# A change to a kernel

A Trainium2 kernel in raw Bass. Each change is traced through the code before it is run; then its result is given, and at the end why.

## The inputs

The reference program's inputs, by name, type and shape:

~~~text
L0_attn_x: float32 [16, 256, 128]
L0_attn_Wq: float32 [128, 128]
L0_attn_Wk: float32 [128, 128]
L0_attn_Wv: float32 [128, 128]
L0_attn_Wo: float32 [128, 128]
L0_ffn_Wr: float32 [8, 128]
L0_ffn_A: float32 [8, 64, 128]
L0_ffn_Bw: float32 [8, 128, 64]
L1_attn_Wq: float32 [128, 128]
L1_attn_Wk: float32 [128, 128]
L1_attn_Wv: float32 [128, 256]
L1_attn_Wg: float32 [128, 256]
L1_attn_Wo: float32 [256, 128]
L1_attn_gn_weight: float32 [64]
L1_ffn_Wqkv: float32 [6, 128, 3072]
L1_ffn_q_scale: float32 [6, 64]
L1_ffn_k_scale: float32 [6, 64]
L1_ffn_Wo: float32 [6, 1024, 128]
L1_ffn_ln_g: float32 [6, 128]
L1_ffn_ln_b: float32 [6, 128]
L1_ffn_W1: float32 [6, 128, 682]
L1_ffn_b1: float32 [6, 682]
L1_ffn_W2: float32 [6, 341, 128]
L1_ffn_b2: float32 [6, 128]
~~~

## The kernel

This version passes the check below. Parts that the changes do not touch are left out, as marked.

~~~python
from contextlib import ExitStack
import numpy as np
import concourse.bass as bass
from concourse import mybir
F32 = mybir.dt.float32
ALU = mybir.AluOpType
ACT = mybir.ActivationFunctionType
AX = mybir.AxisListType.X
P = 128
B, T, D = 16, 256, 128
PAD = 40
TILES = T // P
NEG = -1e30
# ... lines 14 to 17 left out
PER = CH // T
AH, AD = 16, 8
A_SCALE = 1.0 / float(np.sqrt(np.float32(AD)))
E, R = 8, 64
EC = E * R // P
RH, RK, RV = 4, 32, 64
DEPTH, WH, WD, WIN = 6, 16, 64, 32
INNER = WH * WD
HALF = 8
STEPS = TILES * (WH // HALF)
NPAIR = HALF // 2
NWIN = P // WIN
# ... lines 30 to 33 left out
a_xcopy a_proj a_vproj a_qmasked a_ktaken a_vtaken a_scored a_masked a_maxed a_biased a_exped a_turned a_taken
a_summed a_totalled a_odone a_oturned a_otaken a_wo_done a_added
e_gated e_mixed e_made e_applied e_added
# ... lines 37 to 45 stand in the diff
    return count + 1
def scoped(phase):
    def run(nc, sem, *args):
        with ExitStack() as stack:
            phase(nc, sem, lambda name, shape: stack.enter_context(nc.sbuf_tensor(name, shape, F32)), *args)
    return run
def program(nc, h, out):
    def sb(name, shape):
        return nc.alloc_sbuf_tensor(name, shape, F32)
    sems = {}
    def sem(name):
        if name not in sems:
            sems[name] = nc.alloc_semaphore(name)
        return sems[name]
    xT = sb("xT", [P, B + 1, PAD + T])
    ident = sb("ident", [P, P])
    mean_w = sb("mean_w", [P, P])
    half_mean = [sb(f"half_mean{i}", [P, P]) for i in range(2)]
    norm = sb("norm", [P, B * T])
    logv = sb("logv", [P, B * T])
    eps_col = sb("eps_col", [P, 1])
    banks = nc.alloc_psum_tensor("banks", [P, 8, 512], F32)
# ... lines 68 to 77 left out
    r_wv = sb("r_wv", [P, RH * RV])
    r_wg = sb("r_wg", [P, RH * RV])
    r_wo = sb("r_wo", [P, 2, P])
# ... lines 81 to 92 stand in the diff
    loaded = sem("loaded")
    n_loads = [0]
    with nc.Block() as block:
        @block.sync
        def _(sp):
            def load(dst, src):
                sp.dma_start(dst, src).then_inc(loaded, 16)
                n_loads[0] += 1
            for b in range(0, B, 4):
                load(xT[:, b:b + 4, PAD:], h["x"][:, b:b + 4, :])
            for dst, name in ((ident, "ident"), (a_w, "a_w"), (a_hm, "a_hm"), (a_mask, "a_mask"),
                              (e_wr, "e_wr"), (e_a, "e_a"), (e_b, "e_b"), (e_spread, "e_spread"),
                              (r_w, "r_w"), (r_wv, "r_wv"), (r_wg, "r_wg"), (r_wo, "r_wo"),
                              (r_tab, "r_tab"), (r_hm, "r_hm"), (r_decay, "r_decay"), (w_base, "w_base"),
                              (w_mask, "w_mask")):
# ... lines 108 to 114 stand in the diff
        @block.vector
        def _(dve):
            nc.vector.memset(xT[:, :, 0:PAD], 0.0)
            nc.vector.memset(xT[:, B, PAD:], 0.0)
            nc.vector.memset(mean_w[:], 1.0 / D)
# ... lines 120 to 123 left out
    layer_norm(nc, sem, 0, False, xT, norm, logv, mean_w, half_mean, eps_col, banks, None)
    head_attention(nc, sem, xT, norm, banks, ident, a_w, a_hm, a_mask)
    layer_norm(nc, sem, 1, False, xT, norm, logv, mean_w, half_mean, eps_col, banks, None)
    experts(nc, sem, xT, norm, banks, ident, e_wr, e_a, e_b, e_spread, e_before)
    layer_norm(nc, sem, 2, False, xT, norm, logv, mean_w, half_mean, eps_col, banks, None)
    retention(nc, sem, xT, norm, logv, banks, ident, eps_col, r_w, r_wv, r_wg, r_wo, r_gn, r_tab, r_decay, r_hm)
    layer_norm(nc, sem, 3, False, xT, norm, logv, mean_w, half_mean, eps_col, banks, None)
    kept = sb("kept", [P, B, T])
    moved = sem("moved")
    with nc.Block() as block:
        @block.vector
        def _(dve):
            for b in range(0, B, PER):
                nc.vector.tensor_copy(kept[:, b:b + PER, :], xT[:, b:b + PER, PAD:PAD + T]).then_inc(moved, 1)
        @block.scalar
        def _(act):
            for b in range(0, B, PER):
                act.wait_ge(moved, b // PER + 1)
# ... lines 142 to 151 stand in the diff
        @block.vector
        def _(dve):
            for b in range(0, B, PER):
                nc.vector.tensor_tensor(kept[:, b:b + PER, :], kept[:, b:b + PER, :], xT[:, b:b + PER, PAD:PAD + T],
                                        ALU.add).then_inc(summed, 1)
        @block.sync
        def _(sp):
            for b in range(0, B, PER):
                sp.wait_ge(summed, b // PER + 1)
                sp.dma_start(out[:, b:b + PER, :], kept[:, b:b + PER, :]).then_inc(stored, 16)
            sp.wait_ge(stored, 16 * (B // PER))
def layer_norm(nc, sem, turn, mlp, xT, norm, logv, mean_w, half_mean, eps_col, banks, col, prefetch=None):
    mean_in, centred = sem("ln_mean"), sem("ln_centred")
    squared, var_in, logged = sem("ln_squared"), sem("ln_var"), sem("ln_logged")
    inverse, scaled = sem("ln_inverse"), sem("ln_scaled")
# ... lines 167 to 169 left out
    def chunk(buf, c):
        return buf[:, c * CH:(c + 1) * CH]
    def of(buf):
        return buf.rearrange("p (b t) -> p b t", b=PER)
    def stream(c, rows, back):
        return xT[rows, c * PER:(c + 1) * PER, PAD - back:PAD - back + T]
    with nc.Block() as block:
# ... lines 177 to 216 left out
        def _(act):
# ... lines 218 to 223 left out
            if mlp:
                for c in range(NCH // 2):
                    act.wait_ge(scaled, passed(done + c + 1))
                    nc.scalar.activation(chunk(norm, c), chunk(norm, c), ACT.Identity, bias=col[:, 1:2],
                                         scale=col[:, 0:1])
@scoped
def head_attention(nc, sem, sb, xT, norm, banks, ident, w, head_mask, mask):
    xa = sb("a_x", [P, T])
    q = sb("a_q", [P, T])
    kT = sb("a_kT", [P, T])
# ... lines 234 to 238 left out
    mx = sb("a_max", [P, 2, 8])
    bias = sb("a_bias", [P, 2, 8])
# ... lines 241 to 243 left out
    oT = sb("a_oT", [P, T])
    xcopy, proj, vproj = sem("a_xcopy"), sem("a_proj"), sem("a_vproj")
    qmasked, ktaken, vtaken = sem("a_qmasked"), sem("a_ktaken"), sem("a_vtaken")
    scored, masked, maxed, biased = sem("a_scored"), sem("a_masked"), sem("a_maxed"), sem("a_biased")
    exped, turned, taken, summed = sem("a_exped"), sem("a_turned"), sem("a_taken"), sem("a_summed")
    totalled, odone, oturned, otaken = sem("a_totalled"), sem("a_odone"), sem("a_oturned"), sem("a_otaken")
    wo_done, added = sem("a_wo_done"), sem("a_added")
    def part(buf, tile):
        lo = 0 if tile == 0 else 4 * P
# ... lines 253 to 269 left out
                pool.sem_inc(sem("gate"), 1)
# ... lines 271 to 321 left out
            def values(b, r):
                n = b * 4 + r
                if r == 0:
                    pe.wait_ge(odone, passed(b))
                    pe.wait_ge(vtaken, passed(b + 1))
                pe.wait_ge(taken, passed(n * 2 + 2))
                pt = probsT[r % 2]
                for s in range(4):
                    hd = 4 * r + s
                    cols = slice(hd * AD, (hd + 1) * AD)
                    nc.tensor.matmul(banks[:, 1, hd * AD:(hd + 1) * AD], pt[:, s, :], v[:, 0, cols],
                                     start=True, stop=True)
                    for k in range(2):
                        last = nc.tensor.matmul(banks[:, 1, P + hd * AD:P + (hd + 1) * AD],
                                                pt[:, 4 + 2 * s + k, :], v[:, k, cols],
                                                start=(k == 0), stop=(k == 1))
                last.then_inc(summed, 1)
# ... lines 339 to 398 left out
            def add(b):
                dve.wait_ge(wo_done, passed(b + 1))
                rows = xT[:, bass.ds(b, 1), PAD:PAD + T].rearrange("p b t -> p (b t)")
                nc.vector.tensor_tensor(rows, rows, banks[:, 0, T:2 * T], ALU.add).then_inc(added, 1)
# ... lines 403 to 468 left out
    lg = sb("e_lg", [B, E])
# ... lines 470 to 474 left out
    tot = sb("e_tot", [B, 1])
# ... lines 476 to 481 left out
    gated, mixed, made, applied, added = (sem("e_gated"), sem("e_mixed"), sem("e_made"), sem("e_applied"),
                                          sem("e_added"))
# ... lines 484 to 558 left out
def retention(nc, sem, sb, xT, norm, spare, banks, ident, eps_col, w, wv, wg, wo, gn, tab, decay, head_mask):
# ... lines 560 to 568 left out
    ss = sb("r_ss", [P, TILES * RH])
    rs = sb("r_rs", [P, TILES * RH])
    power = sb("r_power", [P, TILES * RH])
    oT = sb("r_oT", [P, 2, T])
    xcopy, qk, vg, qktaken, rotated = sem("r_xcopy"), sem("r_qk"), sem("r_vg"), sem("r_qktaken"), sem("r_rotated")
    vgtaken, scored, decayed, summed = sem("r_vgtaken"), sem("r_scored"), sem("r_decayed"), sem("r_summed")
    squared, sums, ssum, inv = sem("r_squared"), sem("r_sums"), sem("r_ssum"), sem("r_inv")
    weighted, scaled = sem("r_weighted"), sem("r_scaled")
    gated, turned, took, wo_done, added = sem("r_gated"), sem("r_turned"), sem("r_took"), sem("r_wo"), sem("r_added")
    ready, kmasked = sem("r_ready"), sem("r_kmasked")
# ... lines 579 to 586 left out
    with nc.Block() as block:
# ... lines 588 to 594 left out
                    pool.sem_inc(sem("gate"), 1)
# ... lines 596 to 606 left out
        def _(pe):
            def iteration(i, k, live):
# ... lines 609 to 626 left out
                if live(1):
# ... lines 628 to 631 left out
                    for hd in range(RH):
                        cols = slice(hd * RV, (hd + 1) * RV)
# ... lines 634 to 673 left out
        def _(dve):
            def iteration(i, k, live):
# ... lines 676 to 697 left out
                if live(0):
# ... lines 699 to 702 left out
                    nc.vector.tensor_tensor(att[:, :, 2, :], banks[:, 6, :].rearrange("p (h q) -> p h q", q=P),
                                            decay[:, :, 0:P], ALU.mult).then_inc(decayed, 1)
                if live(1):
                    dve.wait_ge(inv, passed(i))
                    dve.wait_ge(weighted, passed(i))
                    nc.vector.tensor_tensor(o[:], o[:], rs[:].unsqueeze(2).broadcast_to([P, TILES * RH, RV]),
                                            ALU.mult).then_inc(scaled, 1)
                    dve.wait_ge(scaled, passed(i))
                    nc.vector.tensor_tensor(o[:].rearrange("p h d -> p (h d)"), o[:].rearrange("p h d -> p (h d)"),
                                            g[1 - k][:].rearrange("p t n -> p (t n)"), ALU.mult).then_inc(gated, 1)
                if live(2):
                    dve.wait_ge(wo_done, passed(i - 1))
                    rows = xT[:, bass.ds(i - 2, 1), PAD:PAD + T].rearrange("p b t -> p (b t)")
                    nc.vector.tensor_tensor(rows, rows, banks[:, 3, 0:T], ALU.add).then_inc(added, 1)
            pipeline(dve, iteration)
        @block.scalar
        def _(act):
            def iteration(i, k, live):
# ... lines 721 to 732 left out
                        .then_inc(squared, 1)
                if live(2):
                    act.wait_ge(turned, passed(i - 1))
# ... lines 736 to 770 stand in the diff
        for j in range(STEPS):
            one(j, 0, lambda lag: lag <= j)
        with eng.Fori(1, B) as seq:
            for j in range(STEPS):
# ... lines 775 to 780 stand in the diff
            for dst, name in ((m_w1, "m_w1"), (m_w2, "m_w2"), (m_col, "m_col")):
                sp.dma_start(dst[:], h[name][bass.ds(layer, 1)].squeeze(0)).then_inc(S["mlp_weights"], 16)
            sp.wait_ge(S["mlp_weights"], layer * 48 + 48)
# ... lines 784 to 951 stand in the diff
                    dve.wait_ge(S["sums"], passed(n(0)))
# ... lines 953 to 1036 stand in the diff
def gated_mlp(nc, sem, sb, layer, xT, norm, banks, w1, w2, col):
    gel = [sb(f"m_gel{m}", [MC, CH]) for m in range(MG)]
    hid = [[sb(f"m_hid{k}{m}", [MC, CH]) for m in range(MG)] for k in range(2)]
    up, gelued, made = sem("m_up"), sem("m_gelued"), sem("m_made")
    down, residual, weights = sem("m_down"), sem("m_residual"), sem("w_weights")
    done = layer * NCH
    def b1(m, vg):
        return col[0:MC, 3 + 2 * m + vg:4 + 2 * m + vg]
# ... lines 1045 to 1051 stand in the diff
            def w_up(c, m, first=False):
                if not first:
                    pe.wait_ge(made, passed((done + c - 1) * MG + m + 1))
                for vg in range(2):
                    last = nc.tensor.matmul(banks[0:MC, 2 * m + vg, :], w1[:, 2 * m + vg, :],
                                            norm[:, bass.ds(c * CH, CH)], start=True, stop=True)
                last.then_inc(up, 1)
            def w_down(c, k, m):
                if m == 0:
                    pe.wait_ge(residual, passed(done + c - k))
# ... lines 1062 to 1093 left out
        def _(dve):
# ... lines 1095 to 1099 left out
            def add(c, k):
                dve.wait_ge(down, passed(done + c + 1))
                rows = xT[:, bass.ds(c * PER, PER), PAD:PAD + T]
                nc.vector.scalar_tensor_tensor(out=rows, in0=banks[:, 6 + k, :].rearrange("p (b t) -> p b t", b=PER),
                                               scalar=col[:, 2:3], in1=rows, op0=ALU.add, op1=ALU.add)\
                    .then_inc(residual, 1)
# ... lines 1106 to 1113 left out
def arranged(x, **w):
# ... lines 1115 to 1136 left out
    cos, sin = np.tile(np.cos(ang), (2 * RH, 1)), np.tile(np.concatenate([-np.sin(ang), np.sin(ang)]), (RH, 1))
    both = np.stack([cos, sin], 1)
# ... lines 1139 to 1141 left out
    rel = np.arange(T)[None] - p[:, None]
    t["r_decay"] = np.where(rel[:, None] >= 0, gamma[None, :, None] ** np.maximum(rel, 0)[:, None], 0).astype(f)
    half = np.arange(0, WD, 2, dtype=f)
    freq = (f(1) / f(10000) ** (half / f(WD))).astype(f)
    pos = np.arange(T, dtype=f)
    ang = (pos[:, None] * freq[None]).astype(f)
# ... lines 1148 to 1161 stand in the diff
        m = m.reshape(*m.shape[:-1], 2, MLP)
        m = np.concatenate([m, np.zeros((*m.shape[:-1], MG * MC - MLP), m.dtype)], -1)
        return np.moveaxis(m.reshape(*m.shape[:-1], MG, MC), -2, -3).reshape(*m.shape[:-2], 2 * MG, MC)
# ... lines 1165 to 1183 left out
~~~

## The check

Each version is built for the chip and then run in the instruction-level simulator with its race detector on. The run must end, and the outputs must be finite and agree with the reference within bounds. A version can fail by a data race, a semaphore race, a deadlock, NaN or inf, wrong values, a read of memory that it has not written, or a refusal by the build. The simulator fills memory that was never written with NaN and refuses most reads of bytes that still belong to an earlier tile.

## Change 1, to the kernel above

~~~diff
--- before.py
+++ after.py
@@ -37,9 +37,10 @@
 r_xcopy r_qk r_vg r_qktaken r_rotated r_vgtaken r_scored r_decayed r_summed r_squared r_sums r_ssum r_inv
 r_weighted r_scaled r_kmasked
 r_gated r_turned r_took r_wo r_added r_ready
-w_shifted0 w_shifted1 w_qk w_q_squared w_k_squared w_k_rotated w_q_rotated w_sums w_guarded w_added w_rnorm
-w_normed w_turned w_k_turned w_q_turned w_v_made w_v_taken w_scored w_masked w_maxed w_biased w_exped
-w_inverse w_p_turned w_p_taken w_valued w_divided w_o_turned w_o_taken w_projected w_residual w_ready w_tabled
+w_shifted0 w_shifted1 w_fused w_fused_taken w_qk w_q_squared w_k_squared w_k_rotated w_q_rotated w_sums w_guarded
+w_logged w_rnorm w_added w_normed w_turned w_q_turned w_k_turned w_u_made w_u_taken w_edged w_scored w_masked w_maxed
+w_centred w_exped w_totalled w_inverse w_weighted w_p_turned w_p_taken w_valued w_y_taken w_y_turned w_residual
+w_ready w_tabled
 m_up m_gelued m_made m_down m_residual
 """.split()
 def passed(count):
@@ -81,12 +82,13 @@
     r_gn = sb("r_gn", [P, RV])
     r_tab = sb("r_tab", [P, 2, 2, T])
     r_decay = sb("r_decay", [P, RH, T])
-    w_qkv = sb("w_qkv", [P, 3 * INNER])
+    w_qk = sb("w_qk", [P, 2 * INNER])
+    w_v = sb("w_v", [P, WH // 2, P])
     w_o = sb("w_o", [P, WH // 2, P])
     w_base = sb("w_base", [P, 2 * TILES, 2 * WD])
     w_scl = sb("w_scl", [P, 2 * WD])
     w_tab = sb("w_tab", [P, 2 * TILES, 2 * WD])
-    w_mask = sb("w_mask", [P, TILES, 2 * WIN])
+    w_mask = sb("w_mask", [P, TILES, 2, P])
     m_w1 = sb("m_w1", [P, 2 * MG, MC])
     m_w2 = sb("m_w2", [MC, MG, P])
     m_col = sb("m_col", [P, 3 + 2 * MG])
@@ -108,7 +110,7 @@
                 load(dst[:], h[name])
             load(e_before[:], h["e_before"].partition_broadcast(B))
             load(r_gn[:], h["r_gn"].partition_broadcast(P))
-            load_window_weights(sp, sem("w_weights"), h, 0, w_qkv, w_o, w_scl)
+            load_window_weights(sp, sem("w_weights"), h, 0, w_qk, w_v, w_o, w_scl)
             for name in COUNTED:
                 sp.sem_inc(sem(name), 1)
             sp.wait_ge(loaded, 16 * n_loads[0])
@@ -142,10 +144,10 @@
                 nc.scalar.activation(xT[:, b:b + PER, PAD:PAD + T],
                                      norm[:, b * T:(b + PER) * T].rearrange("p (b t) -> p b t", b=PER), ACT.Copy)
     with nc.Fori(0, DEPTH) as layer:
-        window_attention(nc, sem, layer, h, xT, norm, logv, banks, ident, w_qkv, w_o, w_base, w_scl, w_tab,
+        window_attention(nc, sem, layer, h, xT, norm, logv, banks, ident, w_qk, w_v, w_o, w_base, w_scl, w_tab,
                          w_mask, m_w1, m_w2, m_col)
         layer_norm(nc, sem, layer + 4, True, xT, norm, logv, mean_w, half_mean, eps_col, banks, m_col,
-                   lambda sp: load_window_weights(sp, sem("w_weights"), h, (layer + 1) % DEPTH, w_qkv, w_o, w_scl))
+                   lambda sp: load_window_weights(sp, sem("w_weights"), h, (layer + 1) % DEPTH, w_qk, w_v, w_o, w_scl))
         gated_mlp(nc, sem, layer, xT, norm, banks, m_w1, m_w2, m_col)
     stored, summed = sem("stored"), sem("summed")
     with nc.Block() as block:
@@ -736,35 +738,35 @@
                     nc.scalar.activation(oT[:].rearrange("p c t -> p (c t)"), banks[:, 0, :], ACT.Copy).then_inc(took, 1)
             pipeline(act, iteration)
 @scoped
-def window_attention(nc, sem, sb, layer, h, xT, spare0, spare1, banks, ident, wqkv, wo, base, scl, tab, mask,
+def window_attention(nc, sem, sb, layer, h, xT, spare0, spare1, banks, ident, wqk, wv, wo, base, scl, tab, mask,
                      m_w1, m_w2, m_col):
     N = B * STEPS
-    LAG = 4
-    xs = [sb(f"w_xs{t}", [P, WIN + P]) for t in range(TILES)]
+    LAG = 3
+    xs = [sb(f"w_xs{t}", [P, P]) for t in range(TILES)]
+    wvo = sb("w_vo", [P, WH, P])
     sq = sb("w_sq", [P, 2, HALF, WD])
     t1 = [sb(f"w_t1{i}", [P, 2 * HALF * WD]) for i in range(2)]
     t2 = [sb(f"w_t2{i}", [P, 2 * HALF * WD]) for i in range(2)]
     ss = [sb(f"w_ss{i}", [P, 2 * HALF]) for i in range(2)]
+    lg = sb("w_lg", [P, 2 * HALF])
     rn = [sb(f"w_rn{i}", [P, 2 * HALF]) for i in range(2)]
-    power = sb("w_power", [P, 2 * HALF])
     qT = [sb(f"w_qT{i}", [P, NPAIR, P]) for i in range(2)]
     kT = sb("w_kT", [P, WH // 2, WIN + T])
-    vd = [sb(f"w_vd{j}", [P, NWIN, NPAIR * WD]) for j in range(STEPS)]
-    pr = [sb(f"w_pr{i}", [P, NPAIR, 2, 2 * WIN]) for i in range(2)]
+    us = [sb(f"w_us{j}", [P, NWIN, 2, P]) for j in range(STEPS)]
+    edge = [sb(f"w_edge{i}", [P, 2, P]) for i in range(2)]
+    pr = [sb(f"w_pr{i}", [P, 2, HALF, WIN]) for i in range(2)]
     mx = [sb(f"w_mx{i}", [P, HALF]) for i in range(2)]
-    bias = [sb(f"w_bias{i}", [P, HALF]) for i in range(2)]
     tot = [sb(f"w_tot{i}", [P, HALF]) for i in range(2)]
     rl = [sb(f"w_rl{i}", [P, HALF]) for i in range(2)]
-    prT = sb("w_prT", [P, NPAIR, P])
-    on = [sb(f"w_on{i}", [P, NPAIR, 2, WD]) for i in range(2)]
-    oT = [sb(f"w_oT{i}", [P, NPAIR, P]) for i in range(WH // HALF)]
+    prT = sb("w_prT", [P, 4, P])
+    ysb = sb("w_y", [P, P])
     S = {n: sem("w_" + n) for n in (
-        "weights mlp_weights shifted0 shifted1 qk q_squared k_squared k_rotated q_rotated sums guarded added rnorm normed turned "
-        "k_turned q_turned v_made v_taken scored masked maxed biased exped inverse p_turned p_taken "
-        "valued divided o_turned o_taken projected residual ready tabled").split()}
-    C = 2 * HALF * WD // 2
-    def pairs(bank):
-        return banks[:, bank:bank + 2, 0:NPAIR * WD].rearrange("p a (g d) -> p a g d", d=WD)
+        "weights mlp_weights shifted0 shifted1 fused fused_taken qk q_squared k_squared k_rotated q_rotated sums "
+        "guarded logged rnorm added normed turned q_turned k_turned u_made u_taken edged scored masked maxed centred "
+        "exped totalled inverse weighted p_turned p_taken valued y_taken y_turned residual ready tabled").split()}
+    C = HALF * WD
+    def tiles(j, seq, lag):
+        return layer * TILES * B + seq * TILES + (j - lag + 1) // 2
     def pipeline(eng, iteration):
         def one(j, seq, live):
             iteration(j, seq, lambda lag: layer * N + seq * STEPS + (j - lag + 1), live)
@@ -775,6 +777,12 @@
                 one(j, seq, lambda lag: True)
         for j in range(LAG):
             one(j, B, lambda lag: lag > j)
+    def fused_bank(par, part):
+        return banks[:, 3 + 2 * par + part, :].rearrange("p (g n) -> p g n", n=P)
+    def fused_weights(par, part):
+        return wvo[:].rearrange("p (u g a) n -> p u a g n", u=2, a=2)[:, part, par]
+    def probabilities(p, half):
+        return p[:, half].rearrange("p h r -> p (h r)")
     with nc.Block() as block:
         @block.sync
         def _(sp):
@@ -784,168 +792,202 @@
             sp.sem_inc(sem("gate"), 1)
         @block.gpsimd
         def _(pool):
-            nc.gpsimd.memset(power[:], -0.5).then_inc(S["ready"], 1)
             nc.gpsimd.memset(kT[:, :, 0:WIN], 0.0).then_inc(S["ready"], 1)
-            pool.wait_ge(S["ready"], passed(layer * 2 + 2))
+            pool.wait_ge(S["ready"], passed(layer + 1))
+            pool.sem_inc(sem("gate"), 1)
             def shift(t, seq):
                 src = xT[:, bass.ds(seq, 1), :].rearrange("p b t -> p (b t)")
-                lo = PAD - WIN + t * P
-                nc.gpsimd.tensor_copy(xs[t][0:64, :], src[0:64, lo:lo + WIN + P]).then_inc(S[f"shifted{t}"], 1)
+                lo = PAD + t * P
                 made = (layer * (B + 1 - t) + seq) * 2
+                nc.gpsimd.tensor_copy(xs[t][0:64, :], src[0:64, lo:lo + P]).then_inc(S[f"shifted{t}"], 1)
                 pool.wait_ge(S[f"shifted{t}"], passed(made + 1))
                 pool.sem_inc(sem("gate"), 1)
-                nc.gpsimd.tensor_copy(xs[t][64:P, :], src[64:P, lo - 1:lo - 1 + WIN + P])\
-                    .then_inc(S[f"shifted{t}"], 1)
+                nc.gpsimd.tensor_copy(xs[t][64:P, :], src[64:P, lo - 1:lo - 1 + P]).then_inc(S[f"shifted{t}"], 1)
                 pool.wait_ge(S[f"shifted{t}"], passed(made + 2))
                 pool.sem_inc(sem("gate"), 1)
-            pool.sem_inc(sem("gate"), 1)
             shift(0, 0)
             def iteration(j, seq, n, live):
-                if live(0):
-                    if j % 2 == 0:
-                        if live(1):
-                            pool.wait_ge(S["v_made"], passed(n(1) * 2))
-                            pool.sem_inc(sem("gate"), 1)
-                        if j == 0:
-                            shift(1, seq)
-                        else:
-                            shift(0, seq + 1)
-                    pool.wait_ge(S["guarded"], passed(n(0)))
-                    if live(2):
-                        pool.wait_ge(S["exped"], passed(n(2)))
-                    nc.gpsimd.tensor_tensor(rn[j % 2][:], ss[j % 2][:], power[:], ALU.pow).then_inc(S["rnorm"], 1)
+                j1 = (j - 1) % STEPS
+                def add(i, name):
+                    pool.wait_ge(S[name], passed(n(0) * 2))
+                    v1 = t1[j % 2][:, i * C:(i + 1) * C].rearrange("p (h s d) -> p h s d", s=2, d=WD // 2)
+                    v2 = t2[j % 2][:, i * C:(i + 1) * C].rearrange("p (h s d) -> p h s d", s=2, d=WD // 2)
+                    nc.gpsimd.tensor_tensor(v1, v1, v2[:, :, ::-1, :], ALU.add).then_inc(S["added"], 1)
+                if live(0) and j % 2 == 0:
+                    if live(1):
+                        pool.wait_ge(S["u_made"], passed(n(1) * 2))
+                        pool.sem_inc(sem("gate"), 1)
+                    if j == 0:
+                        shift(1, seq)
+                    else:
+                        shift(0, seq + 1)
+                if live(1) and j1 < 2:
+                    pool.wait_ge(S["u_taken"], passed(n(1) * 2))
+                    if live(3):
+                        pool.wait_ge(S["valued"], passed(n(3)))
+                    pool.sem_inc(sem("gate"), 1)
+                    nc.gpsimd.tensor_copy(edge[j1][:], us[j1][:, NWIN - 1]).then_inc(S["edged"], 1)
+                if live(0):
+                    add(1, "k_rotated")
+                if live(2):
+                    pool.wait_ge(S["inverse"], passed(n(2)))
+                    p = pr[j % 2]
+                    nc.gpsimd.tensor_tensor(p[:], p[:], rl[j % 2][:].unsqueeze(1).unsqueeze(3)
+                                            .broadcast_to([P, 2, HALF, WIN]), ALU.mult).then_inc(S["weighted"], 1)
+                if live(0):
+                    add(0, "q_rotated")
+                    pool.wait_ge(S["rnorm"], passed(n(0)))
+                    pool.wait_ge(S["added"], passed(n(0) * 2))
+                    for i in range(2):
+                        v1 = t1[j % 2][:, i * C:(i + 1) * C].rearrange("p (h d) -> p h d", d=WD)
+                        nc.gpsimd.tensor_tensor(v1, v1, rn[j % 2][:, i * HALF:(i + 1) * HALF].unsqueeze(2)
+                                                .broadcast_to([P, HALF, WD]), ALU.mult).then_inc(S["normed"], 1)
             pipeline(pool, iteration)
         @block.tensor
         def _(pe):
-            pe.wait_ge(S["weights"], layer * 48 + 48)
+            pe.wait_ge(S["weights"], layer * 64 + 64)
+            for part in range(2):
+                for par in range(2):
+                    rows = slice(64 * par, 64 * par + 64)
+                    for g in range(NPAIR):
+                        last = nc.tensor.matmul(fused_bank(par, part)[:, g], wv[rows, part * NPAIR + g, :],
+                                                wo[rows, part * NPAIR + g, :], start=True, stop=True)
+                    last.then_inc(S["fused"], 1)
             def iteration(j, seq, n, live):
                 t, hh = j // 2, j % 2
-                j1, j2, j3 = (j - 1) % STEPS, (j - 2) % STEPS, (j - 3) % STEPS
+                j1, j2 = (j - 1) % STEPS, (j - 2) % STEPS
                 x = xs[t]
                 def values(a):
-                    pe.wait_ge(S["v_taken"], passed((n(0) - 1) * 2 + a))
+                    if live(1):
+                        pe.wait_ge(S["u_taken"], passed((n(0) - 1) * 2 + a))
                     for w in (2 * a, 2 * a + 1):
-                        for par in range(2):
-                            cols = wqkv[:, 2 * INNER + hh * C:2 * INNER + (hh + 1) * C]\
-                                .rearrange("p (g a d) -> p a g d", a=2, d=WD)[:, par]
-                            lo = (w - 2 * a) * NPAIR * WD
-                            last = nc.tensor.matmul(
-                                banks[64 * par:64 * par + 64, 2, lo:lo + NPAIR * WD].rearrange("p (g d) -> p g d", d=WD),
-                                x[:, WIN * w:WIN * (w + 2)], cols, start=True, stop=True)
-                    last.then_inc(S["v_made"], 1)
-                if live(0):
-                    pe.wait_ge(S["k_squared"], passed(n(0) - 1))
-                    pe.wait_ge(S["q_rotated"], passed((n(0) - 1) * 2))
+                        lo = (w - 2 * a) * 2 * P
+                        for g in range(NPAIR):
+                            first = hh * HALF + 2 * g
+                            last = nc.tensor.matmul(banks[WIN * g:WIN * (g + 1), 2, lo:lo + 2 * P],
+                                                    x[:, WIN * w:WIN * (w + 1)],
+                                                    wvo[:, first:first + 2, :].rearrange("p a n -> p (a n)"),
+                                                    start=True, stop=True)
+                    last.then_inc(S["u_made"], 1)
+                if live(0):
+                    if live(1):
+                        pe.wait_ge(S["k_squared"], passed(n(0) - 1))
+                        pe.wait_ge(S["q_rotated"], passed((n(0) - 1) * 2))
                     if hh == 0:
                         pe.wait_ge(S[f"shifted{t}"], passed((layer * (B + 1 - t) + seq) * 2 + 2))
-                    for i in range(2):
-                        last = nc.tensor.matmul(banks[:, i, :], x[:, WIN:], wqkv[:, i * INNER + hh * C:i * INNER + (hh + 1) * C],
+                    for i in (1, 0):
+                        last = nc.tensor.matmul(banks[:, i, :], x[:], wqk[:, i * INNER + hh * C:i * INNER + (hh + 1) * C],
                                                 start=True, stop=True)
                         last.then_inc(S["qk"], 1)
-                if live(0):
+                    if not live(1):
+                        pe.wait_ge(S["fused_taken"], passed(layer * 4 + 4))
                     values(0)
+                if live(3) and j % 2 == 0:
+                    pe.wait_ge(S["y_taken"], passed(tiles(j, seq, 3)))
+                    nc.tensor.transpose(banks[:, 7, P:2 * P], ysb[:], ident[:]).then_inc(S["y_turned"], 1)
                 if live(1):
-                    pe.wait_ge(S["added"], passed(n(1)))
-                    if live(3):
-                        pe.wait_ge(S["divided"], passed(n(3)))
                     for i in range(2):
-                        if i == 1:
-                            pe.wait_ge(S["normed"], passed(n(1)))
+                        pe.wait_ge(S["normed"], passed((n(1) - 1) * 2 + i + 1))
                         for g in range(NPAIR):
                             lo = i * C + g * P
                             last = nc.tensor.transpose(banks[:, 3 + i, g * P:(g + 1) * P], t1[j1 % 2][:, lo:lo + P],
                                                        ident[:])
                         last.then_inc(S["turned"], 1)
+                if live(0):
+                    values(1)
                 if live(2):
-                    pe.wait_ge(S["exped"], passed(n(2)))
-                    if live(4):
-                        pe.wait_ge(S["residual"], passed(n(4)))
-                    for g in range(NPAIR):
-                        last = nc.tensor.transpose(banks[:, 7, g * P:(g + 1) * P],
-                                                   pr[j2 % 2][:, g].rearrange("p a k -> p (a k)"), ident[:])
+                    if live(1):
+                        pe.wait_ge(S["q_turned"], passed(n(1)))
+                    pe.wait_ge(S["weighted"], passed(n(2)))
+                    for i in range(4):
+                        chunk = probabilities(pr[j2 % 2], i % 2).rearrange("p (a n) -> p a n", n=P)[:, i // 2]
+                        last = nc.tensor.transpose(banks[:, 3, i * P:(i + 1) * P], chunk, ident[:])
                     last.then_inc(S["p_turned"], 1)
-                if live(0):
-                    values(1)
                 if live(1):
+                    pe.wait_ge(S["q_turned"], passed(n(1)))
                     pe.wait_ge(S["k_turned"], passed(n(1)))
-                    pe.wait_ge(S["q_turned"], passed(n(1)))
                     if live(2):
                         pe.wait_ge(S["masked"], passed(n(2)))
                     pe.sem_inc(sem("gate"), 1)
                     tk, hk = j1 // 2, j1 % 2
                     for par in range(2):
                         rows = slice(64 * par, 64 * par + 64)
+                        bank = banks[:, 5 + par, 0:2 * P].rearrange("p (a g r) -> p g a r", a=2, r=WIN)
                         for g in range(NPAIR):
                             for w in range(NWIN):
+                                lo = tk * P + WIN * w
                                 last = nc.tensor.matmul(
-                                    banks[WIN * w:WIN * (w + 1), 5 + par, g * WD:(g + 1) * WD],
+                                    bank[WIN * w:WIN * (w + 1), g],
                                     qT[j1 % 2][rows, g, WIN * w:WIN * (w + 1)],
-                                    kT[rows, hk * NPAIR + g, tk * P + WIN * w:tk * P + WIN * (w + 2)],
+                                    kT[rows, hk * NPAIR + g, lo:lo + 2 * WIN].rearrange("p (a r) -> p a r", r=WIN),
                                     start=True, stop=True)
                     last.then_inc(S["scored"], 1)
-                if live(3):
-                    if live(2):
-                        pe.wait_ge(S["p_taken"], passed(n(2)))
-                    else:
-                        pe.wait_ge(S["residual"], passed(n(4)))
-                    pe.wait_ge(S["divided"], passed(n(3)))
-                    for g in range(NPAIR):
-                        last = nc.tensor.transpose(banks[:, 7, g * P:(g + 1) * P],
-                                                   on[j3 % 2][:, g].rearrange("p a d -> p (a d)"), ident[:])
-                    last.then_inc(S["o_turned"], 1)
                 if live(2):
+                    tv, hv = j2 // 2, j2 % 2
                     pe.wait_ge(S["p_taken"], passed(n(2)))
-                    pe.wait_ge(S["v_taken"], passed(n(2) * 2))
+                    pe.wait_ge(S["u_taken"], passed(n(2) * 2))
+                    if tv == 1:
+                        pe.wait_ge(S["edged"], passed(layer * 2 * B + (seq - (1 if j < 2 else 0)) * 2 + hv + 1))
+                    if hv == 0 and live(3):
+                        pe.wait_ge(S["residual"], passed(tiles(j, seq, 3)))
                     pe.sem_inc(sem("gate"), 1)
-                    for par in range(2):
-                        rows = slice(64 * par, 64 * par + 64)
-                        for g in range(NPAIR):
-                            for w in range(NWIN):
-                                last = nc.tensor.matmul(
-                                    banks[WIN * w:WIN * (w + 1), 3 + par, g * WD:(g + 1) * WD],
-                                    prT[rows, g, WIN * w:WIN * (w + 1)], vd[j2][rows, w, g * WD:(g + 1) * WD],
-                                    start=True, stop=True)
+                    for i in range(4):
+                        par, half = i // 2, i % 2
+                        for w in range(NWIN):
+                            if half == 0:
+                                rhs = us[j2][:, w, par, :]
+                            elif w > 0:
+                                rhs = us[j2][:, w - 1, par, :]
+                            elif tv == 1:
+                                rhs = edge[hv][:, par, :]
+                            else:
+                                continue
+                            chunk = 2 * par + (1 - half)
+                            last = nc.tensor.matmul(banks[WIN * w:WIN * (w + 1), 7, 0:P],
+                                                    prT[:, chunk, WIN * w:WIN * (w + 1)], rhs,
+                                                    start=(hv == 0 and i == 0), stop=(hv == 1 and i == 3))
                     last.then_inc(S["valued"], 1)
-                if live(3):
-                    pe.wait_ge(S["o_taken"], passed(n(3)))
-                    for g in range(NPAIR):
-                        last = nc.tensor.matmul(banks[:, 7, 0:P], wo[:, j3 % 2 * NPAIR + g, :], oT[j3 % 2][:, g, :],
-                                                start=(g == 0), stop=(g == NPAIR - 1))
-                    last.then_inc(S["projected"], 1)
             pipeline(pe, iteration)
         @block.vector
         def _(dve):
-            dve.wait_ge(S["weights"], layer * 48 + 48)
+            dve.wait_ge(S["weights"], layer * 64 + 64)
             nc.vector.tensor_tensor(tab[:], base[:], scl[:].unsqueeze(1).broadcast_to([P, 2 * TILES, 2 * WD]),
                                     ALU.mult).then_inc(S["tabled"], 1)
+            for par in range(2):
+                dve.wait_ge(S["fused"], passed(layer * 4 + 2 + par + 1))
+                nc.vector.tensor_copy(fused_weights(par, 1), fused_bank(par, 1)).then_inc(S["fused_taken"], 1)
             dve.wait_ge(S["tabled"], passed(layer + 1))
             def iteration(j, seq, n, live):
                 t = j // 2
-                j1, j2, j3 = (j - 1) % STEPS, (j - 2) % STEPS, (j - 3) % STEPS
-                if live(4):
-                    dve.wait_ge(S["projected"], passed(n(4)))
-                    s = seq - 1
-                    lo = PAD + (j // 2) * P
+                j1, j2 = (j - 1) % STEPS, (j - 2) % STEPS
+                def rotate(i, name):
+                    src = banks[:, i, :].rearrange("p (h d) -> p h d", d=WD)
+                    for cs, dst in ((0, t1), (1, t2)):
+                        nc.vector.tensor_tensor(
+                            dst[j % 2][:, i * C:(i + 1) * C].rearrange("p (h d) -> p h d", d=WD), src,
+                            tab[:, 2 * t + cs, i * WD:(i + 1) * WD].unsqueeze(1).broadcast_to([P, HALF, WD]),
+                            ALU.mult).then_inc(S[name], 1)
+                if live(0):
+                    dve.wait_ge(S["qk"], passed(n(0) * 2 - 1))
+                    if live(2):
+                        dve.wait_ge(S["turned"], passed(n(2) * 2))
+                    rotate(1, "k_rotated")
+                if live(2):
+                    dve.wait_ge(S["exped"], passed(n(2)))
+                    nc.vector.tensor_reduce(tot[j2 % 2][:], pr[j2 % 2][:].rearrange("p a h r -> p h a r"),
+                                            mybir.AxisListType.XY, ALU.add).then_inc(S["totalled"], 1)
+                    dve.wait_ge(S["totalled"], passed(n(2)))
+                    nc.vector.reciprocal(rl[j2 % 2][:], tot[j2 % 2][:]).then_inc(S["inverse"], 1)
+                if live(0):
+                    dve.wait_ge(S["q_squared"], passed(n(0)))
+                    rotate(0, "q_rotated")
+                if live(3) and j % 2 == 0:
+                    dve.wait_ge(S["y_turned"], passed(tiles(j, seq, 3)))
+                    s = seq - 1 if j == 0 else seq
+                    lo = PAD + (((j - 3) % STEPS) // 2) * P
                     rows = xT[:, bass.ds(s, 1), lo:lo + P].rearrange("p b t -> p (b t)")
-                    nc.vector.tensor_tensor(rows, rows, banks[:, 7, 0:P], ALU.add).then_inc(S["residual"], 1)
-                if live(0):
-                    for i, name in ((1, "k_rotated"), (0, "q_rotated")):
-                        if i == 1:
-                            dve.wait_ge(S["qk"], passed(n(0) * 2))
-                            if live(2):
-                                dve.wait_ge(S["turned"], passed(n(2) * 2))
-                        else:
-                            dve.wait_ge(S["q_squared"], passed(n(0)))
-                        src = banks[:, i, :].rearrange("p (h d) -> p h d", d=WD)
-                        for cs, dst in ((0, t1), (1, t2)):
-                            nc.vector.tensor_tensor(
-                                dst[j % 2][:, i * C:(i + 1) * C].rearrange("p (h d) -> p h d", d=WD), src,
-                                tab[:, 2 * t + cs, i * WD:(i + 1) * WD].unsqueeze(1).broadcast_to([P, HALF, WD]),
-                                ALU.mult).then_inc(S[name], 1)
-                    dve.wait_ge(S["q_rotated"], passed(n(0) * 2))
-                    v1 = t1[j % 2][:].rearrange("p (h s d) -> p h s d", s=2, d=WD // 2)
-                    v2 = t2[j % 2][:].rearrange("p (h s d) -> p h s d", s=2, d=WD // 2)
-                    nc.vector.tensor_tensor(v1, v1, v2[:, :, ::-1, :], ALU.add).then_inc(S["added"], 1)
+                    nc.vector.tensor_tensor(rows, rows, banks[:, 7, P:2 * P], ALU.add).then_inc(S["residual"], 1)
+                if live(0):
                     dve.wait_ge(S["k_squared"], passed(n(0)))
                     nc.vector.tensor_reduce(ss[j % 2][:], sq[:].rearrange("p a h d -> p (a h) d"), AX, ALU.add)\
                         .then_inc(S["sums"], 1)
@@ -953,84 +995,78 @@
                     nc.vector.tensor_scalar(ss[j % 2][:], ss[j % 2][:], 1e-24, None, ALU.max)\
                         .then_inc(S["guarded"], 1)
                 if live(1):
+                    p = pr[j1 % 2]
                     dve.wait_ge(S["scored"], passed(n(1)))
-                    p = pr[j1 % 2]
-                    rows = p[:].rearrange("p g a k -> p (g a) k")
-                    nc.vector.tensor_tensor(p[:].rearrange("p g a k -> p a g k"), pairs(5),
-                                            mask[:, j1 // 2, :].unsqueeze(1).unsqueeze(1)
-                                            .broadcast_to([P, 2, NPAIR, 2 * WIN]), ALU.add).then_inc(S["masked"], 1)
+                    if live(3):
+                        dve.wait_ge(S["p_turned"], passed(n(3)))
+                    nc.vector.tensor_tensor(
+                        p[:].rearrange("p a (b g) r -> p b a (g r)", b=2),
+                        banks[:, 5:7, 0:2 * P].rearrange("p b (a n) -> p b a n", a=2),
+                        mask[:, j1 // 2].unsqueeze(1).broadcast_to([P, 2, 2, P]), ALU.add).then_inc(S["masked"], 1)
                     dve.wait_ge(S["masked"], passed(n(1)))
-                    nc.vector.tensor_reduce(mx[j1 % 2][:], rows, AX, ALU.max).then_inc(S["maxed"], 1)
+                    nc.vector.tensor_reduce(mx[j1 % 2][:], p[:].rearrange("p a h r -> p h a r"),
+                                            mybir.AxisListType.XY, ALU.max).then_inc(S["maxed"], 1)
                     dve.wait_ge(S["maxed"], passed(n(1)))
-                    dve.wait_ge(S["rnorm"], passed(n(1)))
-                    nc.vector.scalar_tensor_tensor(out=bias[j1 % 2][:], in0=mx[j1 % 2][:], scalar=-1.0,
-                                                   in1=rn[j1 % 2][:, 0:HALF], op0=ALU.mult, op1=ALU.mult)\
-                        .then_inc(S["biased"], 1)
-                if live(2):
-                    dve.wait_ge(S["exped"], passed(n(2)))
-                    nc.vector.reciprocal(rl[j2 % 2][:], tot[j2 % 2][:]).then_inc(S["inverse"], 1)
-                    dve.wait_ge(S["inverse"], passed(n(2)))
-                if live(2):
-                    dve.wait_ge(S["valued"], passed(n(2)))
-                    nc.vector.tensor_tensor(on[j2 % 2][:].rearrange("p g a d -> p a g d"), pairs(3),
-                                            rl[j2 % 2][:].rearrange("p (g a) -> p a g", a=2).unsqueeze(3)
-                                            .broadcast_to([P, 2, NPAIR, WD]), ALU.mult).then_inc(S["divided"], 1)
-                if live(0):
-                    dve.wait_ge(S["rnorm"], passed(n(0)))
-                    dve.wait_ge(S["added"], passed(n(0)))
-                    v1 = t1[j % 2][:, C:2 * C].rearrange("p (h d) -> p h d", d=WD)
-                    nc.vector.tensor_tensor(v1, v1, rn[j % 2][:, HALF:].unsqueeze(2).broadcast_to([P, HALF, WD]),
-                                            ALU.mult).then_inc(S["normed"], 1)
+                    nc.vector.tensor_tensor(p[:], p[:], mx[j1 % 2][:].unsqueeze(1).unsqueeze(3)
+                                            .broadcast_to([P, 2, HALF, WIN]), ALU.subtract).then_inc(S["centred"], 1)
             pipeline(dve, iteration)
         @block.scalar
         def _(act):
+            nc.scalar.preload_act_table_set("natural_log_exp_and_others")
+            for par in range(2):
+                act.wait_ge(S["fused"], passed(layer * 4 + par + 1))
+                nc.scalar.activation(fused_weights(par, 0), fused_bank(par, 0), ACT.Copy).then_inc(S["fused_taken"], 1)
             def iteration(j, seq, n, live):
-                j1, j2, j3 = (j - 1) % STEPS, (j - 2) % STEPS, (j - 3) % STEPS
+                j1, j2 = (j - 1) % STEPS, (j - 2) % STEPS
                 def values(a):
-                    act.wait_ge(S["v_made"], passed((n(0) - 1) * 2 + a + 1))
-                    nc.scalar.activation(vd[j][:, 2 * a:2 * a + 2, :].rearrange("p w n -> p (w n)"), banks[:, 2, :],
-                                         ACT.Copy).then_inc(S["v_taken"], 1)
-                if live(0):
-                    act.wait_ge(S["qk"], passed(n(0) * 2 - 1))
-                    act.wait_ge(S["sums"], passed(n(0) - 1))
+                    act.wait_ge(S["u_made"], passed((n(0) - 1) * 2 + a + 1))
+                    if a == 1 and j < 2 and live(4):
+                        act.wait_ge(S["edged"], passed(layer * 2 * B + seq * 2 + j - 1))
+                    nc.scalar.activation(us[j][:, 2 * a:2 * a + 2].rearrange("p w a n -> p (w a n)"), banks[:, 2, :],
+                                         ACT.Copy).then_inc(S["u_taken"], 1)
+                if live(3) and j % 2 == 0:
+                    act.wait_ge(S["valued"], passed(n(3)))
+                    nc.scalar.activation(ysb[:], banks[:, 7, 0:P], ACT.Copy).then_inc(S["y_taken"], 1)
+                if live(2):
+                    act.wait_ge(S["centred"], passed(n(2)))
+                    p = pr[j2 % 2][:].rearrange("p a h r -> p (a h r)")
+                    nc.scalar.activation(p, p, ACT.Exp).then_inc(S["exped"], 1)
+                if live(0):
+                    act.wait_ge(S["qk"], passed(n(0) * 2))
+                    if live(1):
+                        act.wait_ge(S["sums"], passed(n(0) - 1))
                     nc.scalar.activation(sq[:, 0].rearrange("p h d -> p (h d)"), banks[:, 0, :], ACT.Square)\
                         .then_inc(S["q_squared"], 1)
-                if live(0):
-                    values(0)
                     act.wait_ge(S["k_rotated"], passed(n(0) * 2))
                     nc.scalar.activation(sq[:, 1].rearrange("p h d -> p (h d)"), banks[:, 1, :], ACT.Square)\
                         .then_inc(S["k_squared"], 1)
+                    values(0)
                 if live(1):
-                    act.wait_ge(S["turned"], passed(n(1) * 2))
+                    act.wait_ge(S["turned"], passed(n(1) * 2 - 1))
                     nc.scalar.activation(qT[j1 % 2][:].rearrange("p g q -> p (g q)"), banks[:, 3, :], ACT.Copy)\
                         .then_inc(S["q_turned"], 1)
                     hk, lo = j1 % 2, WIN + (j1 // 2) * P
+                    act.wait_ge(S["turned"], passed(n(1) * 2))
                     nc.scalar.activation(kT[:, hk * NPAIR:(hk + 1) * NPAIR, lo:lo + P],
                                          banks[:, 4, :].rearrange("p (g k) -> p g k", k=P), ACT.Copy)\
                         .then_inc(S["k_turned"], 1)
+                if live(0):
+                    values(1)
                 if live(2):
                     act.wait_ge(S["p_turned"], passed(n(2)))
-                    nc.scalar.activation(prT[:].rearrange("p g q -> p (g q)"), banks[:, 7, :], ACT.Copy)\
+                    nc.scalar.activation(prT[:].rearrange("p g q -> p (g q)"), banks[:, 3, :], ACT.Copy)\
                         .then_inc(S["p_taken"], 1)
                 if live(0):
-                    values(1)
-                if live(3):
-                    act.wait_ge(S["o_turned"], passed(n(3)))
-                    nc.scalar.activation(oT[j3 % 2][:].rearrange("p g q -> p (g q)"), banks[:, 7, :], ACT.Copy)\
-                        .then_inc(S["o_taken"], 1)
-                if live(1):
-                    act.wait_ge(S["biased"], passed(n(1)))
-                    for g in range(NPAIR):
-                        for par in range(2):
-                            row, i = pr[j1 % 2][:, g, par, :], 2 * g + par
-                            last = nc.scalar.activation(row, row, ACT.Exp, bias=bias[j1 % 2][:, i:i + 1],
-                                                        scale=rn[j1 % 2][:, i:i + 1], accum_out=tot[j1 % 2][:, i:i + 1])
-                    last.then_inc(S["exped"], 1)
+                    act.wait_ge(S["guarded"], passed(n(0)))
+                    nc.scalar.activation(lg[:], ss[j % 2][:], ACT.Ln, scale=65536.0).then_inc(S["logged"], 1)
+                    act.wait_ge(S["logged"], passed(n(0)))
+                    nc.scalar.activation(rn[j % 2][:], lg[:], ACT.Exp, scale=-0.5).then_inc(S["rnorm"], 1)
             pipeline(act, iteration)
-def load_window_weights(sp, weights, h, layer, wqkv, wo, scl):
+def load_window_weights(sp, weights, h, layer, wqk, wv, wo, scl):
     def of(name):
         return h[name][bass.ds(layer, 1)] if not isinstance(layer, int) else h[name][layer:layer + 1]
-    sp.dma_start(wqkv[:], of("w_qkv").squeeze(0)).then_inc(weights, 16)
+    sp.dma_start(wqk[:], of("w_qk").squeeze(0)).then_inc(weights, 16)
+    sp.dma_start(wv[:], of("w_v").squeeze(0)).then_inc(weights, 16)
     sp.dma_start(wo[:], of("w_o").squeeze(0)).then_inc(weights, 16)
     sp.dma_start(scl[:], of("w_scl").broadcast_to([P, 2 * WD])).then_inc(weights, 16)
 @scoped
@@ -1045,7 +1081,7 @@
     with nc.Block() as block:
         @block.sync
         def _(sp):
-            sp.wait_ge(weights, (layer + 2) * 48)
+            sp.wait_ge(weights, (layer + 2) * 64)
             sp.sem_inc(sem("gate"), 1)
         @block.tensor
         def _(pe):
@@ -1148,14 +1184,17 @@
     power = ((pos - T // 2) / f(WIN // 2)).astype(f)
     scale = ((half + f(0.4 * WD)) / f(1.4 * WD)).astype(f)[None] ** power[:, None]
     cos, sin = np.cos(ang), np.sin(ang)
-    tab = np.stack([np.stack([np.concatenate([cos * m, cos * m], 1) for m in (scale * f(8), 1 / scale)], 1),
-                    np.stack([np.concatenate([sin * m, -sin * m], 1) for m in (scale * f(8), 1 / scale)], 1)], 1)
+    tab = np.stack([np.stack([np.concatenate([cos * m, cos * m], 1) for m in (scale * f(8 * 256), 256 / scale)], 1),
+                    np.stack([np.concatenate([sin * m, -sin * m], 1) for m in (scale * f(8 * 256), 256 / scale)], 1)], 1)
     t["w_base"] = tab.reshape(TILES, P, 2, 2 * WD).transpose(1, 0, 2, 3).reshape(P, 2 * TILES, 2 * WD).astype(f)
     i, j = (p % WIN)[:, None], np.arange(2 * WIN)[None]
     seen = (j >= i) & (j <= i + WIN)
     first = seen & ((j >= WIN) | (p[:, None] >= WIN))
-    t["w_mask"] = np.where(np.stack([first] + [seen] * (TILES - 1), 1), 0, NEG).astype(f)
-    t["w_qkv"] = h["L1_ffn_Wqkv"]
+    m = np.where(np.stack([first] + [seen] * (TILES - 1), 1), 0, NEG).reshape(P, TILES, 2, 1, WIN)
+    t["w_mask"] = np.broadcast_to(m, (P, TILES, 2, NPAIR, WIN)).reshape(P, TILES, 2, P).astype(f)
+    wqkv = h["L1_ffn_Wqkv"]
+    t["w_qk"] = wqkv[:, :, :2 * INNER]
+    t["w_v"] = wqkv[:, :, 2 * INNER:].reshape(DEPTH, D, WH // 2, P).transpose(0, 3, 2, 1)
     t["w_o"] = h["L1_ffn_Wo"].reshape(DEPTH, WH // 2, P, D).transpose(0, 2, 1, 3)
     t["w_scl"] = np.concatenate([h["L1_ffn_q_scale"], h["L1_ffn_k_scale"]], 1)
     def groups(m):
~~~

### Trace

1. Hunks in order.
- `COUNTED` takes the new semaphore names.
- `w_qkv` is split into `w_qk` and `w_v`; `w_mask` becomes [P, TILES, 2, P].
- The weight loader issues four DMAs instead of three, so counts move from 48 to 64.
- `window_attention`: `LAG` goes 4 to 3; `wvo`, `us`, `edge`, `lg`, `ysb` are new; `vd`, `on`, `oT`, `bias`, `power` go.
- Gpsimd gets the rotary adds, both normalisations, the edge copies and the probability scaling.
- Tensor builds Wv·Wo in banks 3 to 6, u in bank 2, probability transposes in bank 3, the accumulated y in bank 7 columns 0:P and its transpose in P:2P.
- Vector and scalar follow; the residual row index is rewritten.
- Host tables: factor 256, wider mask, split weights.

2. Names and weight counts. Every `S` name except `weights` and `mlp_weights` is in `COUNTED`, and those two were waited on without `passed`. The initial load gives 64, each prefetch 64; the waits are `layer * 64 + 64` and `(layer + 2) * 64`, always the full total, so no partial DMA count can satisfy them.

3. Fused weights. Are wvo's banks free before reuse? `fused` counts (part, par) as 1:(0,0), 2:(0,1), 3:(1,0), 4:(1,1). Scalar waits for `layer * 4 + par + 1` and takes part 0; vector waits for 3 and 4 and takes part 1. Banks are 3+2·par+part, so the two row tiles never share a bank. Tensor waits for `passed(layer * 4 + 4)` at the first step before `values(0)`, and `turned` into bank 3 comes later. Head order `(u g a)` gives 8·part+2g+par, matching `wv[rows, part * NPAIR + g]`. Correct.

4. Projections, banks 0 to 2. k is issued first: `qk` is 2n-1 for k and 2n for q. Vector rotates bank 1 on 2n-1, and scalar squares it after `k_rotated`; bank 0 goes scalar first, then vector on `q_squared`. The next write waits for `k_squared` n-1 and `q_rotated` 2(n-1). Bank 2 alternates under `u_made` and `u_taken`. No two engines meet in a bank here.

5. Normalisation. Tables carry 256 for q and k; `Ln` with `scale=65536.0`, then `Exp` at -0.5, gives 1/(256·sqrt(ss)), which cancels it. `ss` is guarded at 1e-24, so the logarithm is finite. `rn` and `ss` reuse is behind `turned` n(2), through `normed`.

6. Scores. Bank 5+par columns are (a g r): 2·4·32 = 256. `pr` is [half, (par g), r], and the mask add's views all have shape [P, 2, 2, 128]. Max and sum run over (a, r) per head. The diagonal key is always seen, so no sum is zero. Before `masked` overwrites `pr`, vector waits for `p_turned` n(3). Bank 5 and 6 reuse waits for `masked` n(2). Each same-engine read after write has its own wait (`masked`, `maxed`, `totalled` and `logged` among them).

7. Values. Chunk i holds half i%2 and parity i//2, so `2 * par + (1 - half)` picks the current window for half 0 and the previous one for half 1; `us[j2][:, w - 1]` or `edge[hv]` matches. Does the bit clearing break the sum? Each quadrant w receives its start at hv=0, i=0; the transpose into bank 7, which also clears bits, is issued before that start on an even step, and none falls between hv=0 and hv=1. The Trainium skill's PSUM page states that a first matmul clears the bank over the written quadrants, so this order matters and it holds.

8. Edge counts. Gpsimd makes `edge[0]`, `edge[1]` per sequence: count seq·2+j1+1. Tensor's wait at j=0 uses seq-1 and hv=0, at j=1 hv=1: matches. Overwriting waits for `valued` n(3), the earlier reader; scalar's overwrite of `us[j]` waits for `edged` seq·2+j-1. The first closes; the second leaves out `passed` and so asks for one copy too few, but tensor's waits on later gpsimd work (`shifted0`, `normed`), ahead of `u_made`, order that overwrite.

9. Could the engines block one another? In one trip, `exped` n(2) needs `centred` from the previous trip; then `inverse`, `weighted`, `p_turned`, `p_taken`, `scored`, `masked` follow. Scalar reaches `rnorm` only after `p_taken`, and gpsimd issues `weighted` before waiting for `rnorm`. The y path takes `valued` from the previous trip. No cycle appears.

10. Which tile does the residual belong to? The iteration index gives `n(3) = layer * N + seq * STEPS + (j - 2)`. At seq=1, j=0 this is 2: sequence 0, step 1, tile 0. At seq=1, j=2 it is 4: sequence 0, step 3, tile 1. The transposed y at j=2 therefore still belongs to seq-1, and `tiles(2, 1, 3)` is 2, sequence 0's second tile.

11. The destination is `s = seq - 1 if j == 0 else seq` with `lo = PAD + (((j - 3) % STEPS) // 2) * P`.
- At seq=1, j=0: s=0, lo=PAD. Right.
- At seq=1, j=2: (2-3)%4 = 3, lo=PAD+128, but s=1. Sequence 0's second-tile result is added to sequence 1.
- A middle trip, seq=8, j=2: sequence 7's tile goes to row 8.
- The drain, seq=16, j=2: sequence 15's tile goes to row 16, the extra row of `xT` with B+1 rows, so in bounds.
Is j=2 ever reached at seq=0 with `live(3)`? The prologue needs 3 <= 2, so no, and sequence 0's second half never gets any attention residual. Nothing later corrects it.

12. Does that wrong row race first? Gpsimd's `shift(1, seq)` reads row seq's second tile in trip j=0. Vector's write at j=2 waits for `y_turned`, which tensor issues after its qk at j=2, itself behind `shifted1`. The write is ordered after the read. At j=2 `shift(0, seq + 1)` reads another row, and in row 16 only up to PAD+127, so the drain's write at PAD+128 is disjoint.

13. Remaining operands. Gpsimd touches SBUF only. SBUF growth is a few KiB and the total cannot be formed from the printed lines. Whether `preload_act_table_set` exists is not shown.

14. Weighing: waits, banks and widths hold as printed. The certain fault is the row at j=2: in each of six layers half of the residual lands one sequence late, finite and ordered. The forecast is a finished run with values far from the reference.

Verdict before the run: it gives wrong values (chance of passing: 4 in 100).

### Result

The version failed with a data race.

~~~text
PsumBankConflict: PSUM bank conflict (core 0): Activation READ(banks) and the earlier PE WRITE(banks) both use PSUM bank 2, partitions 0-31, and nothing orders them: the earlier instruction is PE instruction #2885 and engine Activation is only synchronized with PE instructions through #2880.
Prior Instruction I-2800 :  PE Matmult out=[dt.float32@banks_set+1280:[[4096, 32], [1, 256]]] in=[dt.float32@w_vo_set:[[2048, 128], [1, 256]], dt.float32@w_xs0_set+96:[[128, 128], [1, 32]]] start_tensor_calc=True stop_tensor_calc=True tile_size=(128, 32) tile_position=(0, 0) 
Current Instruction I-4027 : ACT Activation wait:S[w_u_made]>=R[Activation_tmp_4024] out=[dt.float32@w_us0_set:[[1024, 128], [1, 512]]] in=[dt.float32@banks_set+1024:[[4096, 128], [1, 512]], 0, 1, 0] func=ActivationFunctionType.Copy  update:S[w_u_taken]++1
~~~

## Why change 1 failed

Another version passed the same check. Against the failing version:

~~~diff
--- before.py
+++ after.py
@@ -858,7 +858,7 @@
                 j1, j2 = (j - 1) % STEPS, (j - 2) % STEPS
                 x = xs[t]
                 def values(a):
-                    if live(1):
+                    if live(1) or a:
                         pe.wait_ge(S["u_taken"], passed((n(0) - 1) * 2 + a))
                     for w in (2 * a, 2 * a + 1):
                         lo = (w - 2 * a) * 2 * P
@@ -945,7 +945,7 @@
                             chunk = 2 * par + (1 - half)
                             last = nc.tensor.matmul(banks[WIN * w:WIN * (w + 1), 7, 0:P],
                                                     prT[:, chunk, WIN * w:WIN * (w + 1)], rhs,
-                                                    start=(hv == 0 and i == 0), stop=(hv == 1 and i == 3))
+                                                    start=(hv == 0 and i == 0), stop=(hv == 1 and i == (2 if w + tv == 0 else 3)))
                     last.then_inc(S["valued"], 1)
             pipeline(pe, iteration)
         @block.vector
@@ -983,7 +983,7 @@
                     rotate(0, "q_rotated")
                 if live(3) and j % 2 == 0:
                     dve.wait_ge(S["y_turned"], passed(tiles(j, seq, 3)))
-                    s = seq - 1 if j == 0 else seq
+                    s = seq - 1 if j < LAG else seq
                     lo = PAD + (((j - 3) % STEPS) // 2) * P
                     rows = xT[:, bass.ds(s, 1), lo:lo + P].rearrange("p b t -> p (b t)")
                     nc.vector.tensor_tensor(rows, rows, banks[:, 7, P:2 * P], ALU.add).then_inc(S["residual"], 1)
~~~

The rule is in the message: one PSUM bank and quadrant, two engines, nothing ordering them. In `values`, `if live(1):` now guards the wait `pe.wait_ge(S["u_taken"], passed((n(0) - 1) * 2 + a))` for both halves. On the first step of each layer (j=0, seq=0) `live(1)` is false.

`values(0)` then writes bank 2 and increments `u_made`. The blocks before `values(1)` need `live(3)` or `live(1)`, so `values(1)` follows directly and overwrites bank 2 while scalar may still be reading the first half.

The printed operands fit. `w_xs0_set+96` is window 3 (32·3), which belongs to a=1, and column 256 of bank 2 is its `lo`. The read starts at column 0 of the bank and writes `w_us0_set` from its start, so it is scalar's `values(0)`. Four window-2 matmuls after #2880 make #2885 the first of window 3. Scalar's `u_made` wait covers only #2880.

Hunk 1, `if live(1) or a:`, restores the wait: with layer 0 and n(0)=1 it asks for `passed(1)`, scalar's first copy. That cures the ordering. The earlier kernel waited on `v_taken` unconditionally.

A run on a chip could go wrong too: the PSUM page says such a pair, when the two accesses overlap in time, raises `PSUM_COLLISION` with wrong reads, and the copy could also take windows 2 and 3 as 0 and 1.

The trace in hindsight. Step 4 is wrong: "Bank 2 alternates under `u_made` and `u_taken`. No two engines meet in a bank here." It assumed that the `u_taken` wait runs on every call. `if live(1):` stands above it, and the prologue's `lambda lag: lag <= j` makes `live(1)` false at j=0. The first trip of `values(0)`, `values(1)` by hand shows two writes to bank 2 with no wait for scalar's copy.

Step 11's row error follows from the printed lines and is a second fault; the passing version does not have it. The run stopped at the race, so its effect is not run. Step 14 ranked it first only because the race was missed. Its statement that "waits, banks and widths hold as printed" is false for the same reason as step 4, and so is its forecast of a finished run.

Step 7 checked only the start flags. At `tv` 0, `w` 0, the `continue` skips i=3, the only trip that sets `stop`. The PSUM page says `last_mm` has no observable effect on hardware; what the checker would say is not run.

To carry over. When a wait in a software pipeline is put under a liveness test, run the first step of the prologue for every call it guards: a wait on an earlier iteration may be skipped there, but one on the same iteration's first half may not.
